# A change to a kernel

A Trainium2 kernel in raw Bass. Each change is traced through the code before it is run; then its result is given, and at the end why.

## The inputs

From the reference program:

~~~python
kernel_name = 'mk_gnn_preln_d1_gnn_r8_7dddfc'
_drawn_inputs = setup_inputs
def setup_inputs(seed: int=0):
    np.random.seed(seed)
    _w = jnp.asarray
    def _rec_inputs():
        import jax
        import jax.numpy as jnp
        _gk = jax.random.key(seed)
        x = -0.0003713 + 1 * jax.random.normal(jax.random.fold_in(_gk, 1), (6250, 256), jnp.float32)
        _s = jax.random.randint(jax.random.fold_in(_gk, 2), (50000,), 0, 6250, jnp.int32)
        _d = jax.random.randint(jax.random.fold_in(_gk, 3), (50000,), 0, 6250, jnp.int32)
        _loop = jnp.arange(6250, dtype=jnp.int32)
        src = jnp.concatenate([_s, _d, _loop])
        dst = jnp.concatenate([_d, _s, _loop])
        _o = jnp.argsort(dst, stable=True)
        src = src[_o]
        dst = dst[_o]
        return (x, src, dst)
    x, src, dst = _rec_inputs()
    def _L0_gnn_setup():
        import jax, jax.numpy as jnp
        import numpy as np
        N, E, D, K, L = (6250, 200000, 256, 4, 2)
        TAU = 1.0
        def _scatter_mean(src, row, num_segments):
            sums = jax.ops.segment_sum(src, row, num_segments=num_segments)
            cnt = jax.ops.segment_sum(jnp.ones((src.shape[0],), dtype=src.dtype), row, num_segments=num_segments)
            return sums / jnp.maximum(cnt, 1.0)[:, None]
        key = jax.random.key(seed)
        k1, k2, k3, k4, k5 = jax.random.split(key, 5)
        x = jax.random.normal(k1, (N, D), dtype=jnp.float32)
        edge_index = jax.random.randint(k2, (2, E), 0, N, dtype=jnp.int64)
        lim_w = float(np.sqrt(6.0 / (2 * D + D)))
        W = jax.random.uniform(k3, (L, K, 2 * D, D), minval=-lim_w, maxval=lim_w, dtype=jnp.float32)
        lim_e = float(np.sqrt(1.0 / D))
        envW = jax.random.uniform(k4, (L, D, K), minval=-lim_e, maxval=lim_e, dtype=jnp.float32)
        envb = jax.random.uniform(k5, (L, K), minval=-lim_e, maxval=lim_e, dtype=jnp.float32)
        return {'x': x, 'edge_index': edge_index, 'W': W, 'envW': envW, 'envb': envb}
    _L0_gnn_all = _L0_gnn_setup()
    _L0_gnn_in = {k: v for k, v in _L0_gnn_all.items() if k in ('W', 'envW', 'envb')}
    del _L0_gnn_all
    return {'x': x, 'src': src, 'dst': dst, 'L0_gnn_W': _L0_gnn_in['W'], 'L0_gnn_envW': _L0_gnn_in['envW'], 'L0_gnn_envb': _L0_gnn_in['envb']}
def setup_inputs(seed=0):
    import zlib
    import numpy as np
    out = dict(_drawn_inputs(seed))
    spreads = {}
    factors = {'L0_gnn_envb': 4.672}
    for name, (base, spread) in spreads.items():
        noise = np.random.default_rng([zlib.crc32(name.encode()), seed]).standard_normal(out[name].shape)
        drawn = base * np.exp(spread * noise) if base else spread * noise
        out[name] = jnp.asarray(drawn.astype(out[name].dtype))
    for name, factor in factors.items():
        out[name] = (out[name] * factor).astype(out[name].dtype)
    return out
~~~

## The kernel

This version passes the check below. Parts that the changes do not touch are left out, as marked.

~~~python
from contextlib import ExitStack
import concourse.bass as bass
from concourse import mybir
P = 128
ALU = mybir.AluOpType
ACT = mybir.ActivationFunctionType
AX = mybir.AxisListType
F32 = mybir.dt.float32
BF16 = mybir.dt.bfloat16
F16 = mybir.dt.float16
I32 = mybir.dt.int32
LN_EPS = 1e-5
NO_NODE = 1 << 20
UT = 4
RU = 8
LOAD = 7
PER_ROUND = 5
WIN = 8
GROUP = 4
LO_BITS = 14
TILE_BITS = 10
def gnn_kernel(nc, x, src, dst, W, envW, envb, out):
    N, D = x.shape
    E = src.shape[0]
    L, K, D2, _ = W.shape
    DC = D // P
    CC = D2 // P
    NB = -(-N // P)
    TAIL = N - (NB - 1) * P
    R = (NB - 1) // (PER_ROUND + 1)
    SPARSE = R * PER_ROUND + 1
    DENSE = R
    R_ALL = (NB - 1) // PER_ROUND
    LAST_ALL = NB - R_ALL * PER_ROUND
    assert SPARSE + DENSE == NB and L == 2 and TAIL < P and PER_ROUND % 2 == 1
    U = -(-E // (P * UT * RU)) * RU
    TURNS_ALL = U // RU
    TILES = U * UT
    PAIRS = TILES // 2
    STREAM = (NB - 1) * (U - 1) + U
    CH = next(c for c in range(1, 99) if PAIRS % c == 0 and PAIRS // c <= P)
    PR = PAIRS // CH
    assert PR % 2 == 0 and UT == 4 and RU == 8 and TILES < (1 << TILE_BITS) and STREAM < (1 << LO_BITS)
    FULL, REST = divmod(E, 2 * P)
    XG = -(-NB // LOAD)
    HALF = K * D // 2
    assert PAIRS <= HALF
    WINS = DENSE * (P // WIN)
    KEYS = NB * WIN
    ROW = 3 * D + 2
    EARLY = 16
    SLOTS = RU * UT
    GW = GROUP * WIN
    assert 3 * TILES * 2 <= NB * P
    assert (XG - 2) * LOAD <= min((R - 1) * PER_ROUND, NB - DENSE)
    NG = P // GW
    assert NG < PER_ROUND
    BP, WP, WN, DM = 0, NB + 1, NB + 1 + WINS, NB + 1 + 2 * WINS
    WX = DM + R_ALL + 2
    RR = WX + WINS // GROUP
    TT = RR + 1
    LL = TT + 1
    PN = LL + 1
    ctx = ExitStack()
    def sb(name, shape, dt=F32):
        return ctx.enter_context(nc.sbuf_tensor(name, shape, dt))
    def psum(name, shape):
        return ctx.enter_context(nc.psum_tensor(name, shape, F32))
    def sem(name):
        return ctx.enter_context(nc.semaphore(name))
    def take(eng, s, n=1):
        eng.wait_ge(s, n)
        eng.sem_inc(s, -n)
    with ctx:
        zp_dram = [nc.dram_tensor(f"zp{l}_dram", (NB * P, 3 * D), BF16).ap() for l in range(L)]
        z1_dram = nc.dram_tensor("z1_dram", (NB * P, D), F32).ap()
        a_dram = nc.dram_tensor("a_dram", (DENSE, P, NB * P), BF16).ap()
# ... lines 78 to 151 left out
        s_ohf = [sem(f"other_onehots{h}_free") for h in range(2)]
        s_bready = [sem(f"build_places{j}_ready") for j in range(GROUP)]
        s_bfree = [sem(f"build_places{j}_free") for j in range(GROUP)]
        s_win = [sem(f"window{p}_summed") for p in range(2)]
        s_wfree = [sem(f"window{p}_free") for p in range(2)]
# ... lines 157 to 187 left out
        def gather_first(pool, a, b):
            for s in range(a, b):
                pool.indirect_dma_start(
                    out=ring[:, s // UT, s % UT, 0:3 * D], out_offset=None, in_=zp_dram[0],
                    in_offset=bass.IndirectOffsetOnAxis(ap=src_t[:, s:s + 1], axis=0),
                ).then_inc(s_gath[0][s // UT][s // 2 % 2], 16)
        edge_ctx = ExitStack()
        def ed(name, shape, dt=F32):
            return edge_ctx.enter_context(nc.sbuf_tensor(name, shape, dt))
        def edges(name, dt=F32):
            return ed(name, [PR, CH, 2 * P], dt)[:]
        with edge_ctx:
# ... lines 200 to 215 left out
            NT = NB + WINS + 1
# ... lines 217 to 224 left out
            win_n = mix[0:1, 0:WINS]
            most = mix[0:1, WINS:WINS + WINS // GROUP]
            ints = ed("ints", [1, 2, WINS], I32)
            turns_f = ed("turns_f", [1, 4])
# ... lines 229 to 249 left out
            def edge_dmas(first):
                full, rest = divmod(E - first, 2 * P)
                return 16 * (1 + (1 if full % PR else 0) + (1 if rest else 0))
            def xrange(g):
                return g * LOAD, min((g + 1) * LOAD, NB)
            def value(t):
                return zp[:, t, D:3 * D].bitcast(F32)
            with nc.Block() as block:
                @block.sync
                def _(sp):
                    def load_x(g):
                        a, b = xrange(g)
                        full = b - 1 if b == NB else b
                        if b == NB:
                            sp.wait_ge(s_pad, 2)
                            sp.dma_start(zp[0:TAIL, NB - 1, D:3 * D].bitcast(F32),
                                         x[(NB - 1) * P:N, :]).then_inc(s_x[g], 16)
                        if full > a:
                            sp.dma_start(zp[:, a:full, D:3 * D].bitcast(F32), x[a * P:full * P, :].rearrange(
                                "(t p) d -> p t d", p=P)).then_inc(s_x[g], 16)
# ... lines 270 to 303 left out
                    def count_up(tile, step, n, base, per_partition=0):
                        return nc.gpsimd.iota(tile, pattern=[[step, n]], base=base, channel_multiplier=per_partition,
                                              allow_small_or_imprecise_dtypes=True)
# ... lines 307 to 336 left out
                def _(dve):
                    def settle(ins):
                        ins.then_inc(s_vec, 1)
                        take(dve, s_vec)
                    def row_stats(g):
                        a, b = xrange(g)
                        dve.wait_ge(s_x[g], 32 if b == NB and b - 1 > a else 16)
                        for t in range(a, b):
                            nc.vector.bn_stats(stats[:, t - a, :], value(t)).then_inc(s_stat, 1)
                        for t in range(a, b):
                            dve.wait_ge(s_stat, t + 1)
                            nc.vector.bn_aggr(mv[:, t, :], stats[:, t - a, :]).then_inc(s_aggr, 1)
                    def row_norms(g):
                        a, b = xrange(g)
                        dve.wait_ge(s_std, g + 1)
                        nc.vector.reciprocal(rstd[:, a:b], std[:, a:b]).then_inc(s_norm, 1)
                        dve.wait_ge(s_norm, 2 * g + 1)
                        nc.vector.scalar_tensor_tensor(out=nbias[:, a:b], in0=mv[:, a:b, 0], scalar=-1.0,
                                                       in1=rstd[:, a:b], op0=ALU.mult,
                                                       op1=ALU.mult).then_inc(s_norm, 1)
                    def take_high(g):
                        a, b = xrange(g)
                        if g >= 2:
                            dve.wait_ge(s_low, g - 1)
                        dve.wait_ge(s_h, b)
                        nc.vector.tensor_tensor(left[:, g % 2, 0:b - a, :], zp[:, a:b, D:3 * D].bitcast(F32),
                                                zp[:, a:b, 0:D], ALU.subtract).then_inc(s_left, 1)
# ... lines 364 to 376 left out
                    def compare_blocks():
                        for c in range(CH):
                            nc.vector.tensor_scalar(dst_f[:, c, 0:NB], block_end[0:PR, :], dst_f[:, c, 0:1], None,
                                                    ALU.is_gt).then_inc(s_cmp, 1)
                    def move_turned(i):
                        table, h = (src_t, dst_t)[i // 2], i % 2
                        dve.wait_ge(s_turned, i + 1)
                        nc.vector.tensor_copy(table[:, 0:TILES].rearrange("p (v h) -> p v h", h=2)[:, :, h],
                                              mix_ps[h][:, 0:PAIRS]).then_inc(s_moved, 1)
                    def sum_falls():
                        dve.wait_ge(s_nxt, edge_dmas(1))
                        dve.wait_ge(s_turned, 2)
                        settle(nc.vector.tensor_tensor(fall, dst_i, nxt_i, ALU.is_gt))
                        settle(nc.vector.reduce_sum(falls[:, 0:1], fall, AX.XY))
                        dve.wait_ge(s_far, edge_dmas(2 * P))
                        settle(nc.vector.tensor_tensor(fall, dst_i, far_i, ALU.is_equal))
                        nc.vector.reduce_sum(falls[:, 1:2], fall, AX.XY).then_inc(s_cmp, 1)
                    def make_plan():
# ... lines 395 to 416 left out
                        nc.vector.tensor_copy(plan[:, WN:WN + WINS], win_n)
                        settle(nc.vector.tensor_reduce(most, win_n.rearrange("o (g j) -> o g j", j=GROUP), AX.X,
                                                       ALU.max))
                        nc.vector.tensor_copy(plan[:, WX:WX + WINS // GROUP], most)
                        settle(nc.vector.tensor_copy(ints[:], win_f))
                        settle(nc.vector.tensor_scalar(ints[:, 1, :], ints[:, 1, :], TILE_BITS, None,
# ... lines 423 to 464 left out
                    def roots(g):
                        a, b = xrange(g)
                        act.wait_ge(s_aggr, b)
                        nc.scalar.activation(std[:, a:b], mv[:, a:b, 1], ACT.Sqrt, bias=eps[:, 0:1]).then_inc(s_std, 1)
# ... lines 469 to 508 left out
        def mb(name, shape, dt=F32):
            return main_ctx.enter_context(nc.sbuf_tensor(name, shape, dt))
        with main_ctx:
            onehot = mb("onehot", [P, 2, 7, UT, P], BF16)
            counts_sb = mb("counts_sb", [P, NB, P], BF16)
            build_lo = mb("build_lo", [P, GROUP, 2, P], BF16)
            build_key = mb("build_key", [P, GROUP, 2, KEYS], BF16)
            def rounds_of(eng):
                return eng.value_load(plan[0:1, RR:RR + 1], min_val=R, max_val=R_ALL)
            def lasts_of(eng):
                return eng.value_load(plan[0:1, LL:LL + 1], min_val=1, max_val=LAST_ALL)
            def sparse_block(eng, r, i):
                return nc.s_assert_within(eng.snap(r * PER_ROUND + i), 0, NB - 1,
                                          skip_runtime_bounds_check_because="rounds * blocks_per_round < NB")
            ORDER = PER_ROUND + 1
            def block_of(eng, r, dn, k):
                if k < PER_ROUND:
                    return sparse_block(eng, r, k)
                if k == PER_ROUND:
                    return eng.snap(dn + SPARSE)
                return sparse_block(eng, r, k - 1)
            def dense_no(eng, r):
                return eng.value_load(plan[0:1, bass.ds(r + DM, 1)], min_val=0, max_val=DENSE - 1)
            def units_of(eng, blk):
                packed = eng.value_load(plan[0:1, bass.ds(blk + BP, 1)], min_val=1 << LO_BITS,
                                        max_val=(STREAM << LO_BITS) + STREAM)
                lo = nc.s_assert_within(eng.snap(packed % (1 << LO_BITS)), 0, STREAM - 1,
                                        skip_runtime_bounds_check_because="packed so")
                hi = nc.s_assert_within(eng.snap(packed >> LO_BITS), 1, STREAM,
                                        skip_runtime_bounds_check_because="packed so")
                return lo, hi
            def unit_no(u):
                return nc.s_assert_within(u, 0, STREAM - 1,
                                          skip_runtime_bounds_check_because="lo <= unit < hi <= stream")
            STRAIGHT, PLACES = 4, 6
            assert PLACES == STRAIGHT + 2
            def head_units(eng, n, use, between):
                with eng.If(n >= STRAIGHT):
                    for i in range(STRAIGHT):
                        use(i)
                        if i == 1:
                            between()
                with eng.Else():
                    use(0)
                    for i in range(1, STRAIGHT - 1):
                        with eng.If(n > i):
                            use(i)
                    between()
            def more_units(eng, n, use, others=lambda: None):
                with eng.If(n > STRAIGHT):
                    use(STRAIGHT)
                    with eng.If(n > STRAIGHT + 1):
                        use(STRAIGHT + 1)
                        others()
            def reload_rows(eng, g):
                a, b = xrange(g)
                eng.dma_start(zp[:, a:b, 0:3 * D], zp_dram[1][a * P:b * P, :].rearrange(
                    "(t p) d -> p t d", p=P)).then_inc(s_zload[g], 16)
            with nc.Block() as block:
# ... lines 568 to 617 left out
                def _(dve):
                    rounds = rounds_of(dve)
                    def settle(ins):
                        ins.then_inc(s_vec, 1)
                        take(dve, s_vec)
                    for h in range(2):
                        dve.sem_inc(s_ohf[h], 1)
                    for j in range(GROUP):
                        dve.sem_inc(s_bfree[j], 1)
                    dve.sem_inc(s_mixfree, 1)
                    others_from = [dve.alloc_register(f"others_from{h}") for h in range(2)]
                    others_to = [dve.alloc_register(f"others_to{h}") for h in range(2)]
                    def compare(h, u, place):
                        first = dve.snap((u % U) * UT)
                        return nc.vector.tensor_tensor(
                            onehot[:, h, place, :, :], nodes[:, h, :].unsqueeze(1).to_broadcast([P, UT, P]),
                            dst_t[:, bass.ds(first, UT)].unsqueeze(2).to_broadcast([P, UT, P]),
                            ALU.is_equal)
                    def compare_rest(h):
                        start, end = dve.snap(others_from[h]), dve.snap(others_to[h])
                        with dve.If(start < end):
                            with dve.Fori(start, end) as u:
                                take(dve, s_ohf[h])
                                compare(h, unit_no(u), PLACES).then_inc(s_ohr, 1)
                    def bounds(blk):
                        lo, hi = units_of(dve, blk)
                        return blk, lo, hi, dve.snap(hi - lo)
                    def compare_block(head, h):
                        blk, lo, hi, n = head
                        settle(nc.vector.tensor_scalar(nodes[:, h, :], node0[:], block_base[:, bass.ds(blk, 1)], None,
                                                       ALU.add))
                        def use(i):
                            if i:
                                compare(h, unit_no(lo + i), i)
                        head_units(dve, n, use, lambda: None)
                        more_units(dve, n, use)
                        compare(h, lo, 0).then_inc(s_ohset, 1)
                        dve.reg_mov(others_from[h], lo + PLACES)
                        dve.reg_mov(others_to[h], hi)
                    def window_tiles(dn, g, j):
                        w = dve.snap(dn * (NG * GROUP) + (g * GROUP + j))
                        packed = dve.value_load(plan[0:1, bass.ds(w + WP, 1)], min_val=1 << TILE_BITS,
                                                max_val=(TILES << TILE_BITS) + TILES)
                        lo = nc.s_assert_within(dve.snap(packed % (1 << TILE_BITS)), 0, TILES - 1,
                                                skip_runtime_bounds_check_because="packed so")
                        hi = nc.s_assert_within(dve.snap(packed >> TILE_BITS), 1, TILES,
                                                skip_runtime_bounds_check_because="packed so")
                        return w, lo, hi
                    def tile_keys(w, j, t):
                        take(dve, s_bfree[j])
                        for v in range(2):
                            nc.vector.tensor_scalar(build_lo[:, j, v, :], lo16[:], lo_t[:, bass.ds(t + v, 1)],
                                                    None, ALU.is_equal)
                            ins = nc.vector.tensor_scalar(build_key[:, j, v, :], key16[:],
                                                          win_base[:, bass.ds(w, 1)],
                                                          key_t[:, bass.ds(t + v, 1)], ALU.add, ALU.is_equal)
                        ins.then_inc(s_bready[j], 1)
                    def other_keys(tiles, j):
                        w, lo, hi = tiles
                        with dve.If(lo + 2 < hi):
                            with dve.Fori(lo + 2, hi, 2) as t:
                                tile_keys(w, j, nc.s_assert_within(t, 0, TILES - 1,
                                                                   skip_runtime_bounds_check_because="below hi"))
                    def make_keys():
                        room = counts_sb[:].rearrange("p c n -> p (c n)").bitcast(I32)
                        t_n, t_a, t_b = [room[:, i * TILES:(i + 1) * TILES] for i in range(3)]
                        settle(nc.vector.tensor_copy(t_n, dst_t[:]))
                        nc.vector.tensor_scalar(t_a, t_n, 3, None, ALU.logical_shift_right)
                        settle(nc.vector.tensor_scalar(t_b, t_n, WIN - 1, None, ALU.bitwise_and))
                        settle(nc.vector.scalar_tensor_tensor(out=key_t[:, 0:TILES], in0=t_a, scalar=float(KEYS),
                                                              in1=t_b, op0=ALU.mult, op1=ALU.add))
                        nc.vector.tensor_scalar(t_a, src_t[:], P - 1, None, ALU.bitwise_and)
                        settle(nc.vector.tensor_scalar(t_n, src_t[:], 7, None, ALU.logical_shift_right))
                        nc.vector.scalar_tensor_tensor(out=key_t[:, 0:TILES], in0=t_n, scalar=float(WIN),
                                                       in1=key_t[:, 0:TILES], op0=ALU.mult, op1=ALU.add)
                        settle(nc.vector.tensor_copy(lo_t[:, 0:TILES], t_a))
                    def keep_z(blk, par):
                        whole = zp[:, bass.ds(blk, 1), :]
                        settle(nc.vector.tensor_tensor(rest[:], whole[:, :, 0:D], whole[:, :, D:2 * D], ALU.add))
                        nc.vector.tensor_tensor(z_in[:, par, :], rest[:], whole[:, :, 2 * D:3 * D],
                                                ALU.add).then_inc(s_zin, 1)
                    def take_mean(bank):
                        take(dve, s_agg)
                        settle(nc.vector.tensor_scalar(cnt[:, 0:1], agg_ps[:, bank, D:D + 1], 1.0, None, ALU.max))
                        settle(nc.vector.reciprocal(cnt[:, 1:2], cnt[:, 0:1]))
                        nc.vector.tensor_scalar(mean[:], agg_ps[:, bank, 0:D], cnt[:, 1:2], None,
                                                ALU.mult).then_inc(s_mean, 1)
                    def take_logits(l):
                        take(dve, s_logit)
                        settle(nc.vector.tensor_tensor(logits[:], lg_ps[:, 0:K], bias[:, l * K:(l + 1) * K], ALU.add))
                        nc.vector.tensor_reduce(negmax[:], logits[:], AX.X, ALU.max, negate=True).then_inc(s_nmax, 1)
                    def take_weights():
                        take(dve, s_ex)
                        settle(nc.vector.reciprocal(rsum[:], ex[:, K:K + 1]))
                        nc.vector.tensor_scalar(wts[:], ex[:], rsum[:, 0:1], None, ALU.mult).then_inc(s_wts, 1)
                    def combine(l):
                        take(dve, s_zs)
                        for k in range(K):
                            i, j = divmod(k * D, HALF)
                            if j == 0:
                                take(dve, s_half[i])
                            ins = nc.vector.scalar_tensor_tensor(
                                out=mix[:], in0=mix_ps[i][:, j:j + D], scalar=wts[:, k:k + 1], in1=mix[:],
                                op0=ALU.mult, op1=ALU.add)
                            if k < K - 1:
                                settle(ins)
                            else:
                                ins.then_inc(s_over, 1)
                        if l == L - 1:
                            take(dve, s_over)
                            dve.sem_inc(s_mixfree, 1)
                            take(dve, s_xin, 16)
                            take(dve, s_ofree)
                            nc.vector.scalar_tensor_tensor(out=z_out[:], in0=mix[:], scalar=0.0, in1=x_in[:],
                                                           op0=ALU.max, op1=ALU.add).then_inc(s_res, 1)
                    def split():
                        take(dve, s_hi)
                        settle(nc.vector.scalar_tensor_tensor(out=rest[:], in0=mix[:], scalar=0.0,
                                                              in1=parts[:, 0:D], op0=ALU.max, op1=ALU.subtract))
                        settle(nc.vector.tensor_copy(parts[:, D:2 * D], rest[:]))
                        nc.vector.tensor_tensor(parts[:, 2 * D:3 * D], rest[:], parts[:, D:2 * D],
                                                ALU.subtract).then_inc(s_lo, 1)
                    lasts = lasts_of(dve)
                    for l in range(L):
                        first = l == 0
                        if first:
                            keep_z(0, 0)
                        compare_block(bounds(0), 0)
                        compare_rest(0)
                        compare_block(bounds(1), 1)
                        if first:
                            make_keys()
                        take_mean(0)
                        with dve.Fori(0, rounds) as r:
                            dn = dense_no(dve, r)
                            for k in range(ORDER):
                                build = first and k < NG
                                if k != PER_ROUND - 1:
                                    compare_rest((k + 1) % 2 if k < PER_ROUND else 0)
                                tiles = []
                                if build:
                                    for j in range(GROUP):
                                        tiles.append(window_tiles(dn, k, j))
                                        tile_keys(tiles[j][0], j, tiles[j][1])
                                head = None
                                if k < PER_ROUND - 2:
                                    head = bounds(sparse_block(dve, r, k + 2))
                                elif k == PER_ROUND - 1:
                                    head = bounds(sparse_block(dve, r, PER_ROUND))
                                if first and k:
                                    split()
                                if head:
                                    compare_block(head, k % 2 if k < PER_ROUND - 2 else 0)
                                elif k == PER_ROUND:
                                    with dve.If(r + 1 < rounds):
                                        compare_block(bounds(sparse_block(dve, r, PER_ROUND + 1)), 1)
                                take_mean((k + 1) % 2)
                                if first and k == PER_ROUND - 1:
                                    dve.sem_inc(s_zused, 1)
                                take_logits(l)
                                if first:
                                    keep_z(block_of(dve, r, dn, k + 1), (k + 1) % 2)
                                take_weights()
                                if build:
                                    for j in range(GROUP):
                                        other_keys(tiles[j], j)
                                combine(l)
                            if first:
                                split()
                        def last():
                            take_logits(l)
                            take_weights()
                            combine(l)
                            if first:
                                split()
                        last()
                        with dve.If(lasts > 1):
                            with dve.Fori(1, lasts) as i:
                                blk = nc.s_assert_within(dve.snap(rounds * PER_ROUND + i), 0, NB - 1,
                                                         skip_runtime_bounds_check_because="the last blocks by edge")
                                compare_block(bounds(blk), 0)
                                if first:
                                    keep_z(blk, 0)
                                compare_rest(0)
                                take_mean(0)
                                last()
                @block.scalar
                def _(act):
                    rounds = rounds_of(act)
                    act.sem_inc(s_zfs, 16)
                    act.sem_inc(s_hls, 16)
                    act.sem_inc(s_out, 16)
                    act.sem_inc(s_ast, 16)
                    for p in range(2):
                        act.sem_inc(s_wfree[p], 1)
                    def move_windows(dn, g, which):
                        if g == 0 and which[0] == 0:
                            take(act, s_ast, 16)
                        for j in which:
                            take(act, s_win[j % 2])
                            at = g * GW + j * WIN
                            nc.scalar.activation(counts_sb[:, :, at:at + WIN],
                                                 win_ps[j % 2][:, 0:KEYS].rearrange("p (c n) -> p c n", n=WIN),
                                                 ACT.Copy).then_inc(s_evac, 1)
                            take(act, s_evac)
                            act.sem_inc(s_wfree[j % 2], 1)
                        if g == NG - 1 and which[-1] == GROUP - 1:
                            act.dma_start(a_dram[bass.ds(dn, 1), :, :].rearrange("o p e -> p (o e)"),
                                          counts_sb[:].rearrange("p c n -> p (c n)")).then_inc(s_ast, 16)
                    def load_counts(dn):
                        act.dma_start(counts_sb[:].rearrange("p c n -> p (c n)"),
                                      a_dram[bass.ds(dn, 1), :, :].rearrange("o p e -> p (o e)")).then_inc(s_ald, 16)
                    def copy_turned():
                        take(act, s_turn)
                        nc.scalar.activation(turned[:], turn_ps[:], ACT.Copy).then_inc(s_T, 1)
                    def fetch(blk, par, what):
                        if what == "z":
                            to, table, signal = z_in[:, par, :], z1_dram, s_zfetch[par]
                            act.dma_start(to, table[bass.ds(blk * P, P), :]).then_inc(signal, 16)
                            return
                        with act.If(blk < NB - 1):
                            whole = nc.s_assert_within(blk, 0, NB - 2,
                                                       skip_runtime_bounds_check_because="just compared")
                            act.dma_start(x_in[:], x[bass.ds(whole * P, P), :]).then_inc(s_xin, 16)
                        with act.Else():
                            act.dma_start(x_in[0:TAIL, :], x[(NB - 1) * P:N, :]).then_inc(s_xin, 16)
                    def weigh(l, par, meanwhile=lambda: None):
                        take(act, s_nmax)
                        nc.scalar.activation(ex[:, 0:K], logits[:], ACT.Exp, bias=negmax[:, 0:1],
                                             accum_out=ex[:, K:K + 1]).then_inc(s_ex, 1)
                        meanwhile()
                        take(act, s_wts)
                        nc.scalar.activation(mix[:], z_in[:, par, :], ACT.Copy, scale=wts[:, K:K + 1]).then_inc(s_zs, 1)
                        if l == L - 1:
                            take(act, s_out, 16)
                            act.sem_inc(s_ofree, 1)
                    def begin(l):
                        if l < L - 1:
                            take(act, s_over)
                            act.sem_inc(s_mixfree, 1)
                            take(act, s_zfs, 16)
                            take(act, s_hls, 16)
                            nc.scalar.activation(z_out[:], mix[:], ACT.Relu)
                            nc.scalar.activation(parts[:, 0:D], mix[:], ACT.Relu).then_inc(s_hi, 1)
                    def finish(l, blk):
                        if l < L - 1:
                            take(act, s_lo)
                            act.dma_start(zp_dram[l + 1][bass.ds(blk * P, P), :],
                                          parts[:]).then_inc(s_hls, 16)
                            act.dma_start(z1_dram[bass.ds(blk * P, P), :], z_out[:]).then_inc(s_zfs, 16)
                        else:
                            take(act, s_res)
                            with act.If(blk < NB - 1):
                                whole = nc.s_assert_within(blk, 0, NB - 2,
                                                           skip_runtime_bounds_check_because="just compared")
                                act.dma_start(out[bass.ds(whole * P, P), :], z_out[:]).then_inc(s_out, 16)
                            with act.Else():
                                act.dma_start(out[(NB - 1) * P:N, :], z_out[0:TAIL, :]).then_inc(s_out, 16)
                    nc.scalar.activation(negmax[:], ones_col[:], ACT.Exp)
                    lasts = lasts_of(act)
                    for l in range(L):
                        first = l == 0
                        if not first:
                            take(act, s_zfs, 16)
                            take(act, s_hls, 16)
                            act.sem_inc(s_z1[0], 1)
                            act.sem_inc(s_z1[1], 1)
                            fetch(act.snap(rounds * 0), 0, "z")
                            for c in range(CC):
                                act.dma_start(w_sb[:, c, :, :], W[l, :, c * P:(c + 1) * P, :].rearrange(
                                    "k p o -> p k o")).then_inc(s_w[l], 16)
                            for g in range(XG - 2, XG):
                                reload_rows(act, g)
                            take(act, s_ast, 16)
                            load_counts(0)
                        with act.Fori(0, rounds) as r:
                            dn = dense_no(act, r)
                            dn1 = dense_no(act, r + 1)
                            for k in range(ORDER):
                                blk = block_of(act, r, dn, k)
                                if not first:
                                    fetch(block_of(act, r, dn, k + 1), (k + 1) % 2, "z")
                                    fetch(blk, 0, "x")
                                copy_turned()
                                if first and k:
                                    finish(l, block_of(act, r, dn, k - 1))
                                if not first and k == PER_ROUND:
                                    load_counts(dn1)
                                if first and k < NG:
                                    weigh(l, k % 2, lambda: move_windows(dn, k, (0,)))
                                    move_windows(dn, k, (1, 2, 3))
                                    if k == NG - 1:
                                        act.sem_inc(s_built, 1)
                                else:
                                    weigh(l, k % 2)
                                begin(l)
                                if not first or k == ORDER - 1:
                                    finish(l, blk)
                                if first and k == 0:
                                    act.sem_inc(s_zkept, 1)
                        def last(blk):
                            if not first:
                                fetch(blk, 0, "x")
                            copy_turned()
                            weigh(l, 0)
                            begin(l)
                            finish(l, blk)
                        last(nc.s_assert_within(act.snap(rounds * PER_ROUND), 0, NB - 1,
                                                skip_runtime_bounds_check_because="the last blocks by edge"))
                        with act.If(lasts > 1):
                            with act.Fori(1, lasts) as i:
                                blk = nc.s_assert_within(act.snap(rounds * PER_ROUND + i), 0, NB - 1,
                                                         skip_runtime_bounds_check_because="the last blocks by edge")
                                if not first:
                                    fetch(blk, 0, "z")
                                last(blk)
                    act.wait_ge(s_out, 16)
                    take(act, s_ald, 16)
                @block.tensor
                def _(pe):
                    rounds = rounds_of(pe)
                    def turn(l, par):
                        if l:
                            take(pe, s_zfetch[par], 16)
                        else:
                            take(pe, s_zin)
                        for c in range(DC):
                            pe.transpose(turn_ps[:, 0, c, :], z_in[:, par, c * P:(c + 1) * P], ident[:])
                        take(pe, s_mean)
                        for c in range(DC):
                            mm = pe.transpose(turn_ps[:, 1, c, :], mean[:, c * P:(c + 1) * P], ident[:])
                        mm.then_inc(s_turn, 1)
                    def header(blk, into):
                        def bounds():
                            into["lo"], into["hi"] = units_of(pe, blk)
                        def count():
                            into["n"] = pe.snap(into["hi"] - into["lo"])
                            into["at"] = [pe.snap(into["lo"] % RU)]
                        def places(a, b):
                            for i in range(a, b):
                                into["at"].append(pe.snap((into["lo"] + i) % RU))
                        return [bounds, count, lambda: places(1, 3), lambda: places(3, PLACES)]
                    def whole_header(blk):
                        into = {}
                        for step in header(blk, into):
                            step()
                        return into
                    def sparse_sum(l, head, h, bank, between):
                        def add(at, place):
                            if place:
                                take(pe, s_landed[l])
                            if place == PLACES:
                                take(pe, s_ohr)
                            for t in range(UT):
                                rows = ring[:, bass.ds(at, 1), t, :]
                                mm = pe.matmul(agg_ps[:, bank, 0:D + 1], onehot[:, h, place, t, :],
                                               rows[:, :, 2 * D:3 * D + 1], start=place == 0 and t == 0, stop=True,
                                               skip_group_check=True)
                                if t == 0 and place:
                                    mm.then_inc(s_free[l], 1)
                                for part in range(2):
                                    mm = pe.matmul(agg_ps[:, bank, 0:D], onehot[:, h, place, t, :],
                                                   rows[:, :, part * D:(part + 1) * D], start=False, stop=True,
                                                   skip_group_check=True)
                            if place == PLACES:
                                mm.then_inc(s_ohf[h], 1)
                        def add_unit(i):
                            add(head["at"][i], i)
                        take(pe, s_ohset)
                        head_units(pe, head["n"], add_unit, between)
                        def others():
                            with pe.If(head["n"] > PLACES):
                                with pe.Fori(head["lo"] + PLACES, head["hi"]) as u:
                                    add(pe.snap(unit_no(u) % RU), PLACES)
                        more_units(pe, head["n"], add_unit, others)
                    def dense_sum(l, bank, between):
                        if l:
                            for g in range(XG):
                                pe.wait_ge(s_zload[g], 16)
                            take(pe, s_ald, 16)
                        else:
                            take(pe, s_built)
                        for c in range(NB):
                            pe.matmul(agg_ps[:, bank, 0:D + 1], counts_sb[:, c, :], zp[:, c, 2 * D:3 * D + 1],
                                      start=c == 0, stop=True, skip_group_check=True)
                            for part in range(2):
                                pe.matmul(agg_ps[:, bank, 0:D], counts_sb[:, c, :], zp[:, c, part * D:(part + 1) * D],
                                          start=False, stop=True, skip_group_check=True)
                            if c == NB // 4:
                                between()
                    def sums_over():
                        pe.transpose(lg_ps[:, P:2 * P], ident[:], ident[:]).then_inc(s_agg, 1)
                    def window_tiles(dn, g, j):
                        w = pe.snap(dn * (NG * GROUP) + (g * GROUP + j))
                        return pe.value_load(plan[0:1, bass.ds(w + WN, 1)], min_val=1, max_val=TILES)
                    def most_tiles(dn, g):
                        return pe.value_load(plan[0:1, bass.ds(pe.snap(dn * NG + (g + WX)), 1)], min_val=1,
                                             max_val=TILES)
                    def window(dn, g, j, most):
                        p = j % 2
                        take(pe, s_wfree[p])
                        def trip(first):
                            take(pe, s_bready[j])
                            for v in range(2):
                                mm = pe.matmul(win_ps[p][:, 0:KEYS], build_lo[:, j, v, :], build_key[:, j, v, :],
                                               start=first and v == 0, stop=True, skip_group_check=True)
                            mm.then_inc(s_bfree[j], 1)
                        trip(True)
                        with pe.If(most > 2):
                            n = window_tiles(dn, g, j)
                            with pe.If(n > 2):
                                with pe.Fori(2, n, 2) as _:
                                    trip(False)
                        return s_win[p]
                    def tail(l, build, more, steps=()):
                        take(pe, s_T)
                        take(pe, s_mixfree)
                        for c in range(DC):
                            mm = pe.matmul(lg_ps[:, 0:K], turned[:, 0, c, :], envw_sb[:, l, c, :], start=(c == 0),
                                           stop=(c == DC - 1))
                            if c == 0 and more:
                                mm.then_inc(s_agg, 1)
                        mm.then_inc(s_logit, 1)
                        pe.wait_ge(s_w[l], 16 * CC)
                        steps, summed, most = list(steps), None, None
                        window_at = {1: 0, 3: 1, 4: 2, 5: 3}
                        step_at = {2: 1, 6: 3} if build else {0: 1, 2: 1, 4: 1, 6: 1}
                        for i in range(2):
                            for n, (what, c) in enumerate(((0, 0), (0, 1), (1, 0), (1, 1))):
                                w = w_sb[:, (1 - what) * DC + c, :, :].rearrange("p k o -> p (k o)")
                                mm = pe.matmul(mix_ps[i][:, :], turned[:, what, c, :], w[:, i * HALF:(i + 1) * HALF],
                                               start=n == 0, stop=n == 3)
                                if summed is not None:
                                    mm.then_inc(summed, 1)
                                    summed = None
                                if n == 3:
                                    mm.then_inc(s_half[i], 1)
                                place = 4 * i + n
                                if build and place in window_at:
                                    summed = window(*build, window_at[place], most)
                                if build and place == 0:
                                    most = most_tiles(*build)
                                for _ in range(step_at.get(place, 0)):
                                    if steps:
# ... lines 1062 to 1064 left out
                    for l in range(L):
# ... lines 1066 to 1068 left out
                        take(pe, s_landed[l])
                        sparse_sum(l, whole_header(0), 0, 0, lambda: None)
                        sums_over()
                        with pe.Fori(0, rounds) as r:
                            dn = dense_no(pe, r)
                            head = whole_header(block_of(pe, r, dn, 1))
                            for k in range(ORDER):
                                bank = (k + 1) % 2
                                if k == PER_ROUND - 1:
                                    dense_sum(l, bank, lambda: turn(l, k % 2))
                                else:
                                    sparse_sum(l, head, (k + 1) % 2 if k < PER_ROUND else 0, bank,
                                               lambda: turn(l, k % 2))
                                into, steps = {}, ()
                                if k < ORDER - 1 and k + 2 != PER_ROUND:
                                    steps = header(block_of(pe, r, dn, k + 2), into)
                                tail(l, (dn, k) if first and k < NG else None, True, steps)
                                head = into
                        turn(l, 0)
                        tail(l, None, False)
                        with pe.If(lasts > 1):
                            with pe.Fori(1, lasts) as i:
                                blk = nc.s_assert_within(pe.snap(rounds * PER_ROUND + i), 0, NB - 1,
                                                         skip_runtime_bounds_check_because="the last blocks by edge")
                                sparse_sum(l, whole_header(blk), 0, 0, lambda: None)
                                sums_over()
                                turn(l, 0)
                                tail(l, None, False)
_INS = ["x", "src", "dst", "L0_gnn_W", "L0_gnn_envW", "L0_gnn_envb"]
def kernel(**inputs):
# ... lines 1099 to 1103 left out
    for name in _INS:
        a = np.ascontiguousarray(inputs[name])
        arrays[f"in_{name}"] = a
        args.append(nc.dram_tensor(f"in_{name}", a.shape, mybir.dt.from_np(a.dtype), kind="ExternalInput").ap())
    out = nc.dram_tensor("out_x", arrays["in_x"].shape, F32, kind="ExternalOutput").ap()
# ... lines 1109 to 1112 left out
~~~

## The check

Each version is built for the chip and then run in the instruction-level simulator with its race detector on. The run must end, and the outputs must be finite and agree with the reference within bounds. A version can fail by a data race, a semaphore race, a deadlock, NaN or inf, wrong values, a read of memory that it has not written, or a refusal by the build. The simulator fills memory that was never written with NaN and refuses most reads of bytes that still belong to an earlier tile.

## Change 1, to the kernel above

~~~diff
--- before.py
+++ after.py
@@ -771,6 +771,9 @@
                                 elif k == PER_ROUND:
                                     with dve.If(r + 1 < rounds):
                                         compare_block(bounds(sparse_block(dve, r, PER_ROUND + 1)), 1)
+                                if build:
+                                    for j in (0, 1):
+                                        other_keys(tiles[j], j)
                                 take_mean((k + 1) % 2)
                                 if first and k == PER_ROUND - 1:
                                     dve.sem_inc(s_zused, 1)
@@ -779,7 +782,7 @@
                                     keep_z(block_of(dve, r, dn, k + 1), (k + 1) % 2)
                                 take_weights()
                                 if build:
-                                    for j in range(GROUP):
+                                    for j in (2, 3):
                                         other_keys(tiles[j], j)
                                 combine(l)
                             if first:
@@ -841,11 +844,10 @@
                             act.dma_start(x_in[:], x[bass.ds(whole * P, P), :]).then_inc(s_xin, 16)
                         with act.Else():
                             act.dma_start(x_in[0:TAIL, :], x[(NB - 1) * P:N, :]).then_inc(s_xin, 16)
-                    def weigh(l, par, meanwhile=lambda: None):
+                    def weigh(l, par):
                         take(act, s_nmax)
                         nc.scalar.activation(ex[:, 0:K], logits[:], ACT.Exp, bias=negmax[:, 0:1],
                                              accum_out=ex[:, K:K + 1]).then_inc(s_ex, 1)
-                        meanwhile()
                         take(act, s_wts)
                         nc.scalar.activation(mix[:], z_in[:, par, :], ACT.Copy, scale=wts[:, K:K + 1]).then_inc(s_zs, 1)
                         if l == L - 1:
@@ -904,8 +906,9 @@
                                 if not first and k == PER_ROUND:
                                     load_counts(dn1)
                                 if first and k < NG:
-                                    weigh(l, k % 2, lambda: move_windows(dn, k, (0,)))
-                                    move_windows(dn, k, (1, 2, 3))
+                                    move_windows(dn, k, (0, 1))
+                                    weigh(l, k % 2)
+                                    move_windows(dn, k, (2, 3))
                                     if k == NG - 1:
                                         act.sem_inc(s_built, 1)
                                 else:
~~~

### Trace

1. The hunks, in order.
 - Vector, block loop: for `build` steps, `other_keys` for j = 0, 1 is added after the compare work and before `take_mean`. It touches `build_lo`, `build_key`, `s_bfree[0..1]` and `s_bready[0..1]`.
 - Vector, after `take_weights()`: `other_keys` shrinks from j = 0..3 to j = 2, 3.
 - Scalar, `weigh`: the `meanwhile` parameter and its call go.
 - Scalar, block loop: `move_windows(dn, k, (0, 1))` comes before `weigh`, and `(2, 3)` after it. It touches `win_ps[0..1]`, `counts_sb`, `s_win`, `s_wfree`, `s_evac`, `s_ast`, `s_built`.

2. Sizes. N = 6250 gives NB = 49 and KEYS = 49*8 = 392. GW = 32, so NG = 4; PER_ROUND = 5, ORDER = 6. Build steps are k = 0..3, and the dense sum is at k = 4. No buffer, shape or tag changes, so space is unaffected.

3. First added wait: `other_keys(tiles[0], 0)` begins each trip with `take(dve, s_bfree[j])`. At round 0, k = 0, `s_bfree[0]` starts at 1 and the first `tile_keys` takes it to 0. The next increment is the tensor engine's `mm.then_inc(s_bfree[j], 1)` in `trip(True)` of window 0, at place 1 of `tail(k)`. Can the tensor engine reach that place while Vector stands before `take_mean` of step k?
 - `sparse_sum` at k = 0 takes `s_ohset`, given by `compare_block(bounds(1), 1)` before the loop. Units past PLACES need `s_ohr`, given by `compare_rest(1)` at the start of step 0, before the added lines.
 - `turn(0, 0)` takes `s_zin` from `keep_z(0, 0)` and `s_mean` from `take_mean(0)`, both before the loop. At k = 2 both come from Vector step 1.
 - `tail` takes `s_T`, from Scalar's `copy_turned`, which precedes `move_windows`, and `s_mixfree`, which is 1 initially and later comes from `begin(k-1)` on Scalar.
 - `begin(k-1)` takes `s_over` from `combine(k-1)`, an earlier Vector step.
 Nothing on this path needs anything Vector issues after the added lines, so the first trip of window 0 runs.

4. Middle trips. Say window 0 has 6 tiles: Vector loops t = lo+2, lo+4, and the tensor engine loops 2, 4. Each Vector take of `s_bfree[0]` matches one tensor trip and each trip takes one `s_bready[0]`. The change moves these trips without altering their number. The plan entries WP and WN are built in `make_plan`, partly left out, but their use is as before. With 2 tiles or fewer, both sides skip the loop.

5. Window 1 sits at place 3. Between the windows are the matmuls at places 2 and 3. Does either wait on Vector's weights? They write `mix_ps[0]`, already acquired by `s_mixfree`, and wait on nothing new. Place 2 carries the `s_win[0]` increment. Window 1 takes `s_wfree[1]`, which is 1 initially or comes from Scalar's move of window 3 in the previous build step. It then trades keys with `other_keys(1)`. Place 4 writes `mix_ps[1]` and increments `s_win[1]`. Vector is then free for `take_mean`, whose `s_agg` was already given by the first `lg_ps` matmul in this tail.

6. Scalar now takes `s_win[0]` and `s_win[1]` before `s_nmax`. Is there a cycle through `s_nmax`? Both window sums need only keys that Vector builds before `take_mean`, and steps 3 to 5 need no exponent or weights. Before the moves Scalar runs `finish(k-1)`, which takes `s_lo`. That comes from `split()` in Vector step k, before the added lines; its `s_hi` comes from the earlier `begin(k-1)`. No cycle closes.

7. Windows 2 and 3. Window 2, at place 4, takes `s_wfree[0]`, released once Scalar has moved window 0. Its later trips need `other_keys(2)`, after `take_weights`. That waits for `s_ex`, which Scalar issues after moving 0 and 1 and taking `s_nmax`. Vector gives `s_nmax` without needing windows 2 or 3. Scalar then takes `s_wts`, issues `s_zs`, and only afterwards takes `s_win[0]` for window 2. Window 3 needs `s_wfree[1]`, released by the move of window 1. Vector's `combine` needs `s_zs` and both `s_half`; the second is at place 7, past window 3, whose keys are issued before `combine`. All ends.

8. Could one semaphore collect two increments that different waits meet? The increment of `s_win[0]` for window 2 follows `take(pe, s_wfree[0])`, which follows Scalar's take for window 0. The same holds for `s_win[1]`. Vector alone takes each `s_bfree[j]` and the tensor engine alone increments it after the initial 1. `s_agg` cannot reach 2: the next tail needs `s_T`, hence `s_mean` from the pending `take_mean`.

9. Earlier writes of `counts_sb`. At round 0 Scalar no longer waits for `s_nmax` first. `make_keys` uses this buffer as int scratch, and its last read is settled in `tensor_copy(lo_t..., t_a)`. `tile_keys` follows it, then `s_bready`, the window matmuls and `s_win`, which Scalar takes. In later rounds the dense matmuls at k = 4 read `counts_sb`; the new `s_win` increment is on a later matmul, and the Trainium skill's TensorE page states that matmuls start and complete in program order. The earlier store is closed by `take(act, s_ast, 16)`, which still fires at g = 0 because `which[0] == 0` for `(0, 1)`.

10. Store and build signal: `which[-1] == GROUP - 1` holds for `(2, 3)`, so the store still follows all four moves at g = 3. `s_built` follows as well, with each copy settled by `take(act, s_evac)`.

11. PSUM. While Scalar reads `win_ps[0]`, 392 fp32 or 1568 bytes, the tensor engine may write `win_ps[1]` or `mix_ps`. The skill's PSUM page makes the bank and quadrant the conflict unit. The declarations are left out; window reads already overlapped the other window's writes and the mix matmuls. Reuse of one window waits on `s_wfree`. Vector's reads of `agg_ps` lie behind `s_agg`, and the next sum uses the other bank.

12. Reused operands: `negmax`, `logits` and `ex` are still behind `s_nmax`, `s_ex` and `s_wts`. No remaining `weigh` call passes a third argument. `tiles` is filled before its first use, and its registers live no longer than before. Operands and dtypes are unchanged.

13. Weighing. The riskiest new wait is Vector's `take(dve, s_bfree[j])` before `take_mean`, closed by `mm.then_inc(s_bfree[j], 1)` in a tail that needs only earlier Vector work. The riskiest moved write is `counts_sb`, closed by `take(act, s_win[j % 2])`. The Pool and Sync bodies are left out, but no signal they could take moves behind a dependency on them. The forecast is a pass.

Verdict before the run: it passes the check (chance of passing: 93 in 100).

### Result

The version passed the check.

## Why change 1 passed

A near version deadlocked:

~~~text
DeadlockException: Deadlock detected!
simulate(): machine quiescent with 5 timeline(s) still parked — deadlock:
  Core 0: PE waits for DVE, DVE waits for ACT, ACT waits for PE.
  The program has branches, so an instruction said to be still to come may never run.
  Core 0: PE is stuck at I-9954 (EventSemaphore, just before kernel.py:1022): build_places0_ready (Sem184) is 0 and must be >= 1. DVE I-1615 (TensorScalarPtr, kernel.py:671) adds 1 on each pass of its loop, and DVE is stuck in that loop at I-2467; 7 more instructions would add to it.
[cut]
~~~

From that version to this one:

~~~diff
--- before.py
+++ after.py
@@ -772,4 +772,7 @@
                                     with dve.If(r + 1 < rounds):
                                         compare_block(bounds(sparse_block(dve, r, PER_ROUND + 1)), 1)
+                                if build:
+                                    for j in (0, 1):
+                                        other_keys(tiles[j], j)
                                 take_mean((k + 1) % 2)
                                 if first and k == PER_ROUND - 1:
@@ -780,5 +783,5 @@
                                 take_weights()
                                 if build:
-                                    for j in range(GROUP):
+                                    for j in (2, 3):
                                         other_keys(tiles[j], j)
                                 combine(l)
~~~

It could most easily have broken at Scalar's `move_windows(dn, k, (0, 1))`, which now stands before `weigh`. It takes `s_win[0]` and `s_win[1]` before Scalar issues the `Exp` that increments `s_ex`. A window with more than 2 tiles needs later key pairs from Vector. The line that keeps this right is `for j in (0, 1): other_keys(tiles[j], j)`, placed before `take_mean`. Those keys therefore need neither `s_ex` nor the weights.

The near version kept `for j in range(GROUP)` after `take_weights()`. Its message stops PE on `build_places0_ready` at 0, the semaphore that `tile_keys` increments on Vector. PE waits for DVE, DVE for ACT, ACT for PE. The message as printed names only the first semaphore. The others are likely `s_ex`, taken in `take_weights`, and `s_win[0]`, taken in `move_windows`.

Windows 2 and 3 may stay late: Scalar issues the `Exp` and the `s_zs` activation before `move_windows(dn, k, (2, 3))`, and `combine` comes after their keys. The deciding rule is from the code: keys that a window sum needs must be issued before any Vector wait that depends on Scalar having moved that window. The message confirms the cycle.

The trace in hindsight. The forecast was right. Step 6 decided it, with steps 3 to 5 behind it: "Both window sums need only keys that Vector builds before `take_mean`". Step 7 closed the later pair in the same way.

The recount gives KEYS 392, 1568 bytes and NG 4 again.

Step 3 lists waits on the tensor path but leaves some out. `s_wfree[0]`, taken at the start of window 0, is 1 initially or comes from Scalar's move of window 2 in the previous build step, so it closes no cycle. `s_landed` and, for the first layer, `s_w[0]` are fed by the left-out bodies; step 13 covers those bodies only in general. Step 4 rests on the left-out part of `make_plan` for equal trip counts, and step 11 on left-out PSUM declarations. The pass settles these doubts for the simulator with these inputs; a chip run is not run.

To carry over. When a consumer's wait moves ahead of the instruction that lets the producer engine go on, follow every later trip of the producer's loop, not only the first. Check that all of them are issued before that engine's wait on the consumer.
